# A change to a kernel

A Trainium2 kernel in Tile for eight cores. Each change is traced through the code before it is run; then its result is given, and at the end why.

## The inputs

From the reference program:

~~~python
kernel_name = 'mk_xattn_ffn_d1_seqx_r4_ac5f2b'
~~~

The reference program's inputs, by name, type and shape, before any split over the cores:

~~~text
x: bfloat16 [128, 128, 256]
ctx_1024: bfloat16 [128, 128, 256]
L0_xattn_Wq: bfloat16 [256, 256]
L0_xattn_bq: bfloat16 [256]
L0_xattn_Wkv: bfloat16 [256, 512]
L0_xattn_bkv: bfloat16 [512]
L0_xattn_Wo: bfloat16 [256, 256]
L0_xattn_bo: bfloat16 [256]
L0_ffn_w_router: bfloat16 [256]
L0_ffn_w_block: bfloat16 [256, 256]
~~~

## The kernel

This version passes the check below.

~~~python
import concourse.bass as bass
import concourse.tile as tile
from concourse import mybir
from concourse.libnrt import ArmIdentity
from concourse.kernels.custom_comms.operand import get_peer_info
BF = mybir.dt.bfloat16
FH = mybir.dt.float16
F32 = mybir.dt.float32
ACTF = mybir.ActivationFunctionType
ALU = mybir.AluOpType
AX = mybir.AxisListType
ET = mybir.EngineType
NB = 16
GROUPS = [2, 2, 4, 4, 4]
PIECES = [8, 4, 4]
GELU_AFTER = {0: 12}
def input_shard_spec():
    return {}
def kernel(tc, ins, outs):
    nc = tc.nc
    x, ctx = ins["x"], ins["ctx_1024"]
    out = outs[0]
    const = tc.alloc_tile_pool(name="const", bufs=1)
    big = tc.alloc_tile_pool(name="big", bufs=1)
    work = tc.alloc_tile_pool(name="work", bufs=2)
    small = tc.alloc_tile_pool(name="small", bufs=4)
    ps_s = tc.alloc_tile_pool(name="ps_s", bufs=2, space=bass.MemoryType.PSUM)
    ps_a = tc.alloc_tile_pool(name="ps_a", bufs=4, space=bass.MemoryType.PSUM)
    pid_x = nc.sync.partition_id()
    pid_c = nc.scalar.partition_id()
    x_sb = big.tile([128, NB, 256], BF, name="x_sb")
    c_sb = big.tile([128, NB, 256], BF, name="c_sb")
    wq = const.tile([128, 2, 256], BF, name="wq")
    wkv = const.tile([128, 2, 512], BF, name="wkv")
    wo = const.tile([128, 2, 256], BF, name="wo")
    wb = const.tile([128, 2, 256], BF, name="wb")
    bk16 = const.tile([128, 2], BF, name="bk16")
    bv0 = const.tile([128, 256], BF, name="bv0")
    bo_bc = const.tile([128, 256], BF, name="bo_bc")
    w16 = const.tile([128, 2], BF, name="w16")
    def load_w(eng, t, name):
        eng.dma_start(out=t[:], in_=ins[name][:, :].rearrange("(k p) n -> p k n", p=128))
    starts = [sum(GROUPS[:i]) for i in range(len(GROUPS))]
    def load_x(eng, dst, src, g):
        s = slice(starts[g], starts[g] + GROUPS[g])
        p = pid_x if eng is nc.sync else pid_c
        eng.dma_start(out=dst[:, s, :],
                      in_=src[bass.ds(p * NB + starts[g], GROUPS[g]), :, :].rearrange("b t e -> t b e"))
    load_x(nc.sync, x_sb, x, 0)
    load_x(nc.scalar, c_sb, ctx, 0)
    load_w(nc.sync, wq, "L0_xattn_Wq")
    load_w(nc.scalar, wkv, "L0_xattn_Wkv")
    nc.scalar.dma_start(out=bk16[:], in_=ins["L0_xattn_bkv"][0:256].rearrange("(m p) -> p m", p=128))
    nc.vector.memset(bv0[:], 0.0)
    nc.scalar.dma_start(out=bv0[0:1, :], in_=ins["L0_xattn_bkv"][256:512].rearrange("(o n) -> o n", o=1))
    nc.sync.dma_start(out=bo_bc[:], in_=ins["L0_xattn_bo"][:].rearrange("(o n) -> o n", o=1).to_broadcast([128, 256]))
    load_w(nc.sync, wo, "L0_xattn_Wo")
    load_x(nc.sync, x_sb, x, 1)
    load_x(nc.scalar, c_sb, ctx, 1)
    nc.sync.dma_start(out=w16[:], in_=ins["L0_ffn_w_router"][:].rearrange("(k p) -> p k", p=128))
    for g in range(2, len(GROUPS)):
        load_x(nc.sync, x_sb, x, g)
        load_x(nc.sync, c_sb, ctx, g)
    load_w(nc.sync, wb, "L0_ffn_w_block")
    idf = const.tile([128, 128], F32, name="idf")
    idb = const.tile([128, 128], BF, name="idb")
    idh = const.tile([128, 128], FH, name="idh")
    msk = const.tile([128, 2], F32, name="msk")
    ones0 = const.tile([128, 128], BF, name="ones0")
    half = const.tile([128, 4], F32, name="half")
    nc.gpsimd.memset(idf[:], 0.0)
    nc.gpsimd.affine_select(out=idf[:], in_=idf[:], compare_op=ALU.not_equal, fill=1.0, base=0,
                            pattern=[[-1, 128]], channel_multiplier=1)
    nc.vector.memset(half[:], -0.5)
    nc.vector.memset(ones0[:], 0.0)
    nc.vector.memset(ones0[0:1, :], 1.0)
    nc.vector.tensor_copy(idh[:], idf[:])
    nc.vector.tensor_copy(idb[:], idf[:])
    idv = idf[:].rearrange("p (r a d) -> p a r d", r=4, a=2, d=16)
    for a in range(2):
        nc.vector.tensor_reduce(msk[:, a:a + 1], idv[:, a], axis=AX.XY, op=ALU.add)
    bk = const.tile([128, 2], F32, name="bk")
    nc.vector.tensor_copy(bk[:], bk16[:])
    wsel = const.tile([128, 2, 15], FH, name="wsel")
    wbc = const.tile([128, 2, 256], FH, name="wbc")
    avg = const.tile([128, 128], BF, name="avg")
    nc.gpsimd.memset(wsel[:], 0.0)
    nc.gpsimd.memset(avg[:], 1.0 / 256.0)
    def centre():
        pw = ps_a.tile([128, 256], F32, name="pw", tag="a")
        for k in range(2):
            nc.tensor.matmul(pw[:], lhsT=avg[:], rhs=wb[:, k, :], start=(k == 0), stop=(k == 1))
        for k in range(2):
            nc.vector.tensor_tensor(wbc[:, k, :], wb[:, k, :], pw[:], ALU.subtract)
        pr = ps_a.tile([128, 2], F32, name="pr", tag="a")
        for k in range(2):
            nc.tensor.matmul(pr[:, k:k + 1], lhsT=avg[:], rhs=w16[:, 0:1], start=True, stop=False)
            nc.tensor.matmul(pr[:, k:k + 1], lhsT=avg[:], rhs=w16[:, 1:2], start=False, stop=True)
        dw = small.tile([128, 2], F32, name="dw")
        nc.vector.tensor_tensor(dw[:], w16[:], pr[:], ALU.subtract)
        nc.vector.tensor_scalar(wsel[:, :, 7], dw[:], -64.0, None, ALU.mult)
    vps = []
    for i in range(3):
        t = const.tile([128, 8, 2, 32], BF, name=f"vpad{i}")
        nc.gpsimd.memset(t[:], 0.0)
        vps.append(t)
    x1_all = big.tile([128, NB, 256], FH, name="x1_all")
    xT_all = big.tile([128, NB, 2, 128], FH, name="xT_all")
    xb_all = big.tile([128, NB, 256], FH, name="xb_all")
    out_sb = big.tile([128, NB, 256], BF, name="out_sb")
    every = big.tile([128, 8, NB, 256], BF, name="every")
    mv2 = big.tile([128, NB, 2], F32, name="mv2")
    rstd2 = big.tile([128, NB], F32, name="rstd2")
    sm_all = big.tile([128, NB, 16], F32, name="sm_all")
    qk = {}
    st_ = {}
    exps = {}
    exd = {}
    pvd = {}
    pod = {}
    first_exp_after = {}
    def nosync(inst, prev):
        tc.add_manual_dep(inst.ins, prev.ins.name, mybir.DependencyInfo(mybir.DependencyClass.NoSync, mybir.DependencyReason.DATA),
                          reason="activation table order")
    def raw(i):
        return getattr(i, "inst", i)
    def a_ln(g):
        b0, n = starts[g], GROUPS[g]
        mv = small.tile([128, 4, 2], F32, name="mv")
        for i in range(n):
            st = small.tile([128, 6], F32, name="st")
            e = nc.vector.bn_stats(st[:], x_sb[:, b0 + i, :])
            if i == 0 and exps:
                nosync(e, exps[max(exps)])
            nc.vector.bn_aggr(mv[:, i, :], st[:])
        ve = small.tile([128, 4], F32, name="ve")
        nc.vector.tensor_scalar(ve[:, 0:n], mv[:, 0:n, 1], 1e-5, None, ALU.add)
        rstd = small.tile([128, 4], F32, name="rstd")
        nc.gpsimd.tensor_tensor(rstd[:, 0:n], ve[:, 0:n], half[:, 0:n], ALU.pow)
        nmr = small.tile([128, 4], F32, name="nmr")
        nc.vector.scalar_tensor_tensor(nmr[:, 0:n], mv[:, 0:n, 0], -1.0, rstd[:, 0:n], ALU.mult, ALU.mult)
        xn = work.tile([128, 4, 256], FH, name="xn")
        for i in range(n):
            eng = nc.vector if g == 0 else nc.gpsimd
            eng.tensor_scalar(xn[:, i, :], x_sb[:, b0 + i, :], rstd[:, i:i + 1], nmr[:, i:i + 1], ALU.mult, ALU.add)
        st_[g] = xn
    def a_tr(g):
        b0, n = starts[g], GROUPS[g]
        xn = st_[g]
        pt = ps_a.tile([128, 2, 4, 128], FH, name="pt", tag="a")
        for k in range(2):
            for i in range(n):
                nc.tensor.transpose(pt[:, k, i, :], xn[:, i, k * 128:(k + 1) * 128], idh[:])
        xnT = work.tile([128, 2, 4, 128], FH, name="xnT")
        nc.vector.tensor_copy(xnT[:, :, 0:n, :], pt[:, :, 0:n, :])
        pc = ps_a.tile([128, 2, 4, 128], BF, name="pc", tag="a")
        for k in range(2):
            for i in range(n):
                nc.tensor.transpose(pc[:, k, i, :], c_sb[:, b0 + i, k * 128:(k + 1) * 128], idb[:])
        cT = work.tile([128, 2, 4, 128], BF, name="cT")
        nc.vector.tensor_copy(cT[:, :, 0:n, :], pc[:, :, 0:n, :])
        st_[g] = (xnT, cT)
    def a_qk(g):
        n = GROUPS[g]
        xnT, cT = st_[g]
        qT = work.tile([128, 2, 4, 128], FH, name="qT")
        kT = work.tile([128, 2, 4, 128], FH, name="kT")
        for (w, rhs, dst, bias) in ((wkv, cT, kT, bk), (wq, xnT, qT, None)):
            for m in range(2):
                p = ps_a.tile([128, 4, 128], F32, name="pp", tag="a")
                for k in range(2):
                    nc.tensor.matmul(p[:, 0:n, :], lhsT=w[:, k, m * 128:(m + 1) * 128], rhs=rhs[:, k, 0:n, :],
                                     start=(k == 0), stop=(k == 1))
                if bias is None:
                    nc.scalar.copy(dst[:, m, 0:n, :], p[:, 0:n, :])
                else:
                    nc.scalar.activation(dst[:, m, 0:n, :], p[:, 0:n, :], ACTF.Identity, bias=bias[:, m:m + 1])
        kE = []
        for a in range(2):
            t = work.tile([128, 2, 4, 128], FH, name=f"kE{a}")
            eng = nc.vector if g == 0 else nc.gpsimd
            eng.tensor_scalar(t[:, :, 0:n, :], kT[:, :, 0:n, :], msk[:, a:a + 1], 0.0, ALU.mult, ALU.add)
            kE.append(t)
        for i in range(n):
            qk[starts[g] + i] = (i, cT, qT, kE)
    state = {"gelu_last": None}
    def s_scores(b):
        i, cT, qT, kE = qk[b]
        ex = work.tile([128, 4, 2, 2, 128], BF, name="ex", bufs=4)
        for u in range(2):
            sc = ps_s.tile([128, 2, 2, 2, 128], F32, name="sc")
            for m in range(2):
                for a in range(2):
                    for rl in range(2):
                        r = 2 * u + rl
                        nc.tensor.matmul(sc[:, rl, m, a, :], lhsT=kE[a][32 * r:32 * r + 32, m, i, :],
                                         rhs=qT[32 * r:32 * r + 32, m, i, :], start=True, stop=True,
                                         tile_position=(32 * r, 0))
            e = nc.scalar.activation(ex[:, 2 * u:2 * u + 2], sc[:], ACTF.Exp, scale=0.25)
            if state["gelu_last"] is not None:
                nosync(e, state["gelu_last"])
                state["gelu_last"] = None
            exps[b] = e
        exd[b] = ex
    def s_v(b):
        i, cT, qT, kE = qk[b]
        pv = ps_a.tile([128, 256], F32, name="pv", tag="a")
        nc.tensor.matmul(pv[:], lhsT=ones0[:], rhs=bv0[:], start=True, stop=False)
        for k in range(2):
            nc.tensor.matmul(pv[:], lhsT=cT[:, k, i, :], rhs=wkv[:, k, 256:512], start=False, stop=(k == 1))
        return pv
    def s_sums(b):
        ex = exd[b]
        exf = ex[:].rearrange("p r m a q -> p (r m a) q")
        pm = ps_a.tile([128, 16, 8], F32, name="pm", tag="a")
        nq = 128
        for lv in range(1 + b % 2):
            nq //= 2
            t1 = work.tile([128, 16, nq], BF, name=f"t{lv}")
            nc.vector.tensor_tensor(t1[:], exf[:, :, 0:nq], exf[:, :, nq:2 * nq], ALU.add)
            exf = t1[:]
        for j in range(nq // 8):
            nc.tensor.matmul(pm[:], lhsT=idb[:], rhs=exf[:, :, 8 * j:8 * j + 8], start=(j == 0), stop=(j == nq // 8 - 1))
        sm = sm_all[:, b, :]
        nc.vector.tensor_reduce(sm, pm[:], axis=AX.X, op=ALU.add)
        rec = small.tile([128, 2, 4, 2], F32, name="rec")
        nc.vector.reciprocal(rec[:], sm.rearrange("p (r m a) -> p m r a", r=4, m=2))
        pv = s_v(b)
        vp = vps[b % 3]
        vv = bass.AP(tensor=vp[:].tensor, offset=vp[:].offset, ap=[vp[:].ap[0], [64, 8], [48, 2], [1, 16]])
        nc.vector.tensor_tensor(vv, pv[:].rearrange("p (g a d) -> p g a d", g=8, a=2),
                                rec[:].rearrange("p m r a -> p (m r) a").unsqueeze(3).to_broadcast([128, 8, 2, 16]),
                                ALU.mult)
    def s_xb(b):
        nc.gpsimd.tensor_tensor(xb_all[:, b, :], x_sb[:, b, :], bo_bc[:], ALU.add)
    def s_av(b):
        ex = exd[b]
        vp = vps[b % 3]
        po = ps_a.tile([128, 2, 128], F32, name="po", tag="a")
        for m in range(2):
            for a in range(2):
                for r in range(4):
                    nc.tensor.matmul(po[32 * r:32 * r + 32, m, :], lhsT=vp[:, m * 4 + r, a, :],
                                     rhs=ex[:, r, m, a, :], start=(a == 0), stop=(a == 1),
                                     tile_position=(0, 32 * r))
        oT = work.tile([128, 2, 128], FH, name="oT")
        nc.scalar.copy(oT[:], po[:])
        pod[b] = oT
    def s_x1(b):
        oT = pod[b]
        p1 = ps_a.tile([128, 256], F32, name="p1", tag="a")
        nc.tensor.matmul(p1[:], lhsT=idh[:], rhs=xb_all[:, b, :], start=True, stop=False)
        for m in range(2):
            nc.tensor.matmul(p1[:], lhsT=oT[:, m, :], rhs=wo[:, m, :], start=False, stop=(m == 1))
        nc.scalar.copy(x1_all[:, b, :], p1[:])
        st = small.tile([128, 6], F32, name="st2")
        nc.vector.bn_stats(st[:], x1_all[:, b, :])
        nc.vector.bn_aggr(mv2[:, b, :], st[:])
    def s_xt(b):
        pz = ps_a.tile([128, 2, 128], FH, name="pz", tag="a")
        for k in range(2):
            nc.tensor.transpose(pz[:, k, :], x1_all[:, b, k * 128:(k + 1) * 128], idh[:])
        nc.vector.tensor_copy(xT_all[:, b], pz[:])
    def s_rstd(b0, n):
        ve = small.tile([128, 4], F32, name="ve2")
        nc.vector.tensor_scalar(ve[:, 0:n], mv2[:, b0:b0 + n, 1], 1e-5, None, ALU.add)
        nc.gpsimd.tensor_tensor(rstd2[:, b0:b0 + n], ve[:, 0:n], half[:, 0:n], ALU.pow)
    def topk(b0, n):
        pR = ps_a.tile([8, 128], F32, name="pR", tag="a")
        nc.tensor.matmul(pR[0:n, :], lhsT=rstd2[:, b0:b0 + n], rhs=idf[:], start=True, stop=True)
        rT = small.tile([8, 128], F32, name="rT")
        nc.vector.tensor_copy(rT[0:n], pR[0:n, :])
        pS = ps_a.tile([8, 128], F32, name="pS", tag="a")
        for i in range(n):
            for k in range(2):
                nc.tensor.matmul(pS[:], lhsT=wsel[:, k, 7 - i:15 - i], rhs=xT_all[:, b0 + i, k, :],
                                 start=(i == 0 and k == 0), stop=(i == n - 1 and k == 1))
        ns = small.tile([8, 128], F32, name="ns")
        nc.vector.tensor_tensor(ns[0:n], pS[0:n, :], rT[0:n], ALU.mult)
        cur = ns
        for it in range(4):
            m8 = small.tile([8, 8], F32, name="m8")
            nc.vector.max(m8[0:n], cur[0:n])
            if it < 3:
                nx = small.tile([8, 128], F32, name="nx")
                nc.vector.match_replace(nx[0:n], m8[0:n], cur[0:n], -3.0e38)
                cur = nx
        sel = small.tile([8, 128], BF, name="sel")
        nc.vector.tensor_scalar(sel[0:n], ns[0:n], m8[0:n, 7:8], None, ALU.is_lt)
        pM = ps_a.tile([128, 8], F32, name="pM", tag="a")
        nc.tensor.matmul(pM[:, 0:n], lhsT=sel[0:n, :], rhs=idb[0:n, 0:n], start=True, stop=True)
        rs = rstd2[:, b0:b0 + n]
        gs = small.tile([128, 8], F32, name="gs")
        nc.vector.tensor_tensor(gs[:, 0:n], pM[:, 0:n], rs, ALU.mult)
        us = small.tile([128, 8], F32, name="us")
        nc.vector.tensor_tensor(us[:, 0:n], rs, gs[:, 0:n], ALU.subtract)
        al = small.tile([128, 8], F32, name="al")
        nc.vector.tensor_scalar(al[:, 0:n], us[:, 0:n], 1.0, None, ALU.add)
        be = small.tile([128, 8], F32, name="be")
        nc.vector.scalar_tensor_tensor(be[:, 0:n], us[:, 0:n], -1.0, mv2[:, b0:b0 + n, 0], ALU.mult, ALU.mult)
        return gs, al, be
    def ffn(b0, j0, n, gs, al, be, after):
        last = None
        for i in range(j0, j0 + n):
            b = b0 + i
            ph = ps_a.tile([128, 256], F32, name="ph", tag="a")
            for k in range(2):
                nc.tensor.matmul(ph[:], lhsT=xT_all[:, b, k, :], rhs=wbc[:, k, :], start=(k == 0), stop=(k == 1))
            gl = work.tile([128, 256], BF, name="gl")
            last = nc.scalar.activation(gl[:], ph[:], ACTF.Gelu_apprx_tanh, scale=gs[:, i:i + 1])
            if after is not None:
                nosync(last, after)
            y = work.tile([128, 256], BF, name="y")
            nc.gpsimd.tensor_scalar(y[:], x1_all[:, b, :], al[:, i:i + 1], be[:, i:i + 1], ALU.mult, ALU.add)
            nc.vector.tensor_tensor(out_sb[:, b, :], gl[:], y[:], ALU.add)
        return last
    arms = {ArmIdentity(k, n=128).logical: ArmIdentity(k, n=128) for k in range(128)}
    def route(logical):
        return get_peer_info(arms[logical].pa, arms[logical - logical % 8].pa)
    def exchange(pi, b0, n):
        recv = cc.sems[pi]
        for arm in tc.SwitchCoreId([ET.Pool], n=128):
            r = arm.logical % 8
            if r:
                pr = route(arm.logical)
                cc.remote_dma(every[:, r, b0:b0 + n, :], out_sb[:, b0:b0 + n, :], remote_sem=recv,
                              pid=pr.peer_pid, routing_id=pr.peer_routing_id, dma_engine_mask=pr.peer_dma_mask)
            else:
                if pi == 0:
                    cc.wait_entry_barrier(synchronizes=[every[:]])
                tot = sum(bin(route(arm.logical + j).peer_dma_mask).count("1") for j in range(1, 8))
                cc.wait_inc(recv, tot, acquire=[every[:, :, b0:b0 + n, :]])
        for arm in tc.SwitchCoreId([ET.SP], n=128):
            if arm.logical % 8 == 0:
                nc.sync.dma_start(out=out[b0:b0 + n, :, :].rearrange("b t e -> t b e"), in_=out_sb[:, b0:b0 + n, :])
                for r in range(1, 8):
                    nc.sync.dma_start(out=out[r * NB + b0:r * NB + b0 + n, :, :].rearrange("b t e -> t b e"),
                                      in_=every[:, r, b0:b0 + n, :])
    pstart = [sum(PIECES[:i]) for i in range(len(PIECES))]
    with tc.collective(replica_groups=[list(range(8))], shared_outs=[every[:]], sems=len(PIECES)) as cc:
        with tc.manual_schedule(engines={ET.DVE, ET.Pool, ET.PE, ET.Activation}):
            a_ln(0)
            a_tr(0)
            a_qk(0)
        todo = {}
        for g in range(1, len(GROUPS)):
            p0, pn = starts[g - 1], GROUPS[g - 1]
            todo.setdefault(p0, []).append((a_ln, g))
            todo.setdefault(p0 + max(0, pn - 3), []).append((a_tr, g))
            todo.setdefault(p0 + pn - 1 - (pn > 2), []).append((a_qk, g))
        sel = {}
        for t in range(NB + 5):
            if t < NB:
                s_scores(t)
            if t == 1:
                centre()
            if 0 <= t - 4 < NB:
                s_xt(t - 4)
            if 0 <= t - 3 < NB:
                s_x1(t - 3)
            for f, g in todo.get(t, ()):
                f(g)
            if 0 <= t - 1 < NB:
                s_sums(t - 1)
            if 0 <= t - 2 < NB:
                s_av(t - 2)
                s_xb(t - 2)
            for pi, (b0, n) in enumerate(zip(pstart, PIECES)):
                if t - 4 == b0 + n - 1:
                    for j in range(0, n, 4):
                        s_rstd(b0 + j, min(4, n - j))
                    sel[pi] = list(topk(b0, n)) + [0]
            for pi, (b0, n) in enumerate(zip(pstart, PIECES)):
                if sel.get(pi) is not None and t >= GELU_AFTER.get(pi, NB - 1):
                    m = n if t < NB - 1 or t >= NB + 3 else 2
                    j = sel[pi][3]
                    last = ffn(b0, j, min(m, n - j), *sel[pi][:3], exps[min(t, NB - 1)])
                    sel[pi][3] += m
                    if sel[pi][3] >= n:
                        sel[pi] = None
                        exchange(pi, b0, n)
                    if t < NB - 1:
                        state["gelu_last"] = last
    for p in (ps_a, ps_s, small, work, big, const):
        p.release()
~~~

## The check

Each version is built for the chip and then run in the instruction-level simulator with its race detector on. The run must end, and the outputs must be finite and agree with the reference within bounds. A version can fail by a data race, a semaphore race, a deadlock, NaN or inf, wrong values, a read of memory that it has not written, or a refusal by the build. The simulator fills memory that was never written with NaN and refuses most reads of bytes that still belong to an earlier tile. Tile gives a tile its slot at its first write; tiles of one tag take their slots in the order in which the code first writes them, while other ready work may be reordered; a deadlock over slots is found when the kernel is built. The race detector takes semaphore waits and drains, with what follows from them, as order. Queue order serves between TensorE's matmuls and transposes, except in the row-tile case below; on another engine it does not order a compute instruction's write after an earlier compute instruction's read, whatever the distance. It also counts as data races, when nothing orders them, two engines on one PSUM bank and 32-partition quadrant, reads included; two matmuls from different row tiles of one tiling mode into one bank and quadrant; and two Pool instructions in which different Q7 cores both read or both write the same 16 partitions, the cores being counted from each operand's start partition. A wait on an engine's compute instruction covers its earlier compute instructions. Most reads of SBUF or PSUM bytes last written under another tensor's name are refused, padding included.

## Change 1, to the kernel above

~~~diff
--- before.py
+++ after.py
@@ -13,7 +13,7 @@
 NB = 16
 GROUPS = [2, 2, 4, 4, 4]
 PIECES = [8, 4, 4]
-GELU_AFTER = {0: 12}
+GELU_AFTER = {0: 13}
 def input_shard_spec():
     return {}
 def kernel(tc, ins, outs):
@@ -62,6 +62,8 @@
         load_x(nc.sync, x_sb, x, g)
         load_x(nc.sync, c_sb, ctx, g)
     load_w(nc.sync, wb, "L0_ffn_w_block")
+    ms = tc.manual_schedule(engines={ET.DVE, ET.Pool, ET.PE, ET.Activation})
+    ms.__enter__()
     idf = const.tile([128, 128], F32, name="idf")
     idb = const.tile([128, 128], BF, name="idb")
     idh = const.tile([128, 128], FH, name="idh")
@@ -74,18 +76,22 @@
     nc.vector.memset(half[:], -0.5)
     nc.vector.memset(ones0[:], 0.0)
     nc.vector.memset(ones0[0:1, :], 1.0)
+    nc.vector.tensor_copy(idb[:], idf[:])
     nc.vector.tensor_copy(idh[:], idf[:])
-    nc.vector.tensor_copy(idb[:], idf[:])
     idv = idf[:].rearrange("p (r a d) -> p a r d", r=4, a=2, d=16)
     for a in range(2):
         nc.vector.tensor_reduce(msk[:, a:a + 1], idv[:, a], axis=AX.XY, op=ALU.add)
     bk = const.tile([128, 2], F32, name="bk")
-    nc.vector.tensor_copy(bk[:], bk16[:])
     wsel = const.tile([128, 2, 15], FH, name="wsel")
     wbc = const.tile([128, 2, 256], FH, name="wbc")
     avg = const.tile([128, 128], BF, name="avg")
     nc.gpsimd.memset(wsel[:], 0.0)
     nc.gpsimd.memset(avg[:], 1.0 / 256.0)
+    vps = []
+    for i in range(3):
+        t = const.tile([128, 8, 2, 32], BF, name=f"vpad{i}")
+        nc.gpsimd.memset(t[:], 0.0)
+        vps.append(t)
     def centre():
         pw = ps_a.tile([128, 256], F32, name="pw", tag="a")
         for k in range(2):
@@ -99,11 +105,6 @@
         dw = small.tile([128, 2], F32, name="dw")
         nc.vector.tensor_tensor(dw[:], w16[:], pr[:], ALU.subtract)
         nc.vector.tensor_scalar(wsel[:, :, 7], dw[:], -64.0, None, ALU.mult)
-    vps = []
-    for i in range(3):
-        t = const.tile([128, 8, 2, 32], BF, name=f"vpad{i}")
-        nc.gpsimd.memset(t[:], 0.0)
-        vps.append(t)
     x1_all = big.tile([128, NB, 256], FH, name="x1_all")
     xT_all = big.tile([128, NB, 2, 128], FH, name="xT_all")
     xb_all = big.tile([128, NB, 256], FH, name="xb_all")
@@ -124,71 +125,88 @@
                           reason="activation table order")
     def raw(i):
         return getattr(i, "inst", i)
-    def a_ln(g):
+    def a_ln(g, part=None):
         b0, n = starts[g], GROUPS[g]
+        if part == 1:
+            return a_xn(g)
         mv = small.tile([128, 4, 2], F32, name="mv")
         for i in range(n):
             st = small.tile([128, 6], F32, name="st")
             e = nc.vector.bn_stats(st[:], x_sb[:, b0 + i, :])
-            if i == 0 and exps:
+            if exps:
                 nosync(e, exps[max(exps)])
             nc.vector.bn_aggr(mv[:, i, :], st[:])
         ve = small.tile([128, 4], F32, name="ve")
         nc.vector.tensor_scalar(ve[:, 0:n], mv[:, 0:n, 1], 1e-5, None, ALU.add)
         rstd = small.tile([128, 4], F32, name="rstd")
         nc.gpsimd.tensor_tensor(rstd[:, 0:n], ve[:, 0:n], half[:, 0:n], ALU.pow)
+        st_[g] = (mv, rstd)
+        if part is None:
+            a_xn(g)
+    def a_xn(g):
+        b0, n = starts[g], GROUPS[g]
+        mv, rstd = st_[g]
         nmr = small.tile([128, 4], F32, name="nmr")
         nc.vector.scalar_tensor_tensor(nmr[:, 0:n], mv[:, 0:n, 0], -1.0, rstd[:, 0:n], ALU.mult, ALU.mult)
         xn = work.tile([128, 4, 256], FH, name="xn")
         for i in range(n):
-            eng = nc.vector if g == 0 else nc.gpsimd
+            eng = nc.vector if g <= 1 else nc.gpsimd
             eng.tensor_scalar(xn[:, i, :], x_sb[:, b0 + i, :], rstd[:, i:i + 1], nmr[:, i:i + 1], ALU.mult, ALU.add)
         st_[g] = xn
-    def a_tr(g):
+    def a_tr(g, part=None):
         b0, n = starts[g], GROUPS[g]
-        xn = st_[g]
-        pt = ps_a.tile([128, 2, 4, 128], FH, name="pt", tag="a")
-        for k in range(2):
+        if part != 1:
+            xn = st_[g]
+            pt = ps_a.tile([128, 2, 4, 128], FH, name="pt", tag="a")
+            for k in range(2):
+                for i in range(n):
+                    nc.tensor.transpose(pt[:, k, i, :], xn[:, i, k * 128:(k + 1) * 128], idh[:])
+            xnT = work.tile([128, 2, 4, 128], FH, name="xnT")
+            nc.vector.tensor_copy(xnT[:, :, 0:n, :], pt[:, :, 0:n, :])
+            st_[g, "x"] = xnT
+        if part != 0:
+            pc = ps_a.tile([128, 2, 4, 128], BF, name="pc", tag="a")
+            for k in range(2):
+                for i in range(n):
+                    nc.tensor.transpose(pc[:, k, i, :], c_sb[:, b0 + i, k * 128:(k + 1) * 128], idb[:])
+            cT = work.tile([128, 2, 4, 128], BF, name="cT", bufs=3)
+            nc.vector.tensor_copy(cT[:, :, 0:n, :], pc[:, :, 0:n, :])
+            st_[g, "c"] = cT
+    def a_qk(g, part=None):
+        n = GROUPS[g]
+        if part != 1:
+            qT = work.tile([128, 2, 4, 128], FH, name="qT", bufs=3)
+        if part != 0:
+            kT = work.tile([128, 2, 4, 128], FH, name="kT")
+        for z in range(2):
+            if part == 1 - z or part is None:
+                w, rhs = (wkv, wq)[z], st_[g, "cx"[z]]
+                for m in range(2):
+                    p = ps_a.tile([128, 4, 128], F32, name="pp", tag="a")
+                    for k in range(2):
+                        nc.tensor.matmul(p[:, 0:n, :], lhsT=w[:, k, m * 128:(m + 1) * 128], rhs=rhs[:, k, 0:n, :],
+                                         start=(k == 0), stop=(k == 1))
+                    if z == 1:
+                        nc.scalar.copy(qT[:, m, 0:n, :], p[:, 0:n, :])
+                    else:
+                        nc.scalar.activation(kT[:, m, 0:n, :], p[:, 0:n, :], ACTF.Identity, bias=bk[:, m:m + 1])
+        if part != 0:
+            kE = []
+            for a in range(2):
+                t = work.tile([128, 2, 4, 128], FH, name=f"kE{a}", bufs=3)
+                eng = nc.vector if g <= 1 else nc.gpsimd
+                eng.tensor_scalar(t[:, :, 0:n, :], kT[:, :, 0:n, :], msk[:, a:a + 1], 0.0, ALU.mult, ALU.add)
+                kE.append(t)
+            st_[g, "k"] = kE
+        if part != 1:
             for i in range(n):
-                nc.tensor.transpose(pt[:, k, i, :], xn[:, i, k * 128:(k + 1) * 128], idh[:])
-        xnT = work.tile([128, 2, 4, 128], FH, name="xnT")
-        nc.vector.tensor_copy(xnT[:, :, 0:n, :], pt[:, :, 0:n, :])
-        pc = ps_a.tile([128, 2, 4, 128], BF, name="pc", tag="a")
-        for k in range(2):
-            for i in range(n):
-                nc.tensor.transpose(pc[:, k, i, :], c_sb[:, b0 + i, k * 128:(k + 1) * 128], idb[:])
-        cT = work.tile([128, 2, 4, 128], BF, name="cT")
-        nc.vector.tensor_copy(cT[:, :, 0:n, :], pc[:, :, 0:n, :])
-        st_[g] = (xnT, cT)
-    def a_qk(g):
-        n = GROUPS[g]
-        xnT, cT = st_[g]
-        qT = work.tile([128, 2, 4, 128], FH, name="qT")
-        kT = work.tile([128, 2, 4, 128], FH, name="kT")
-        for (w, rhs, dst, bias) in ((wkv, cT, kT, bk), (wq, xnT, qT, None)):
-            for m in range(2):
-                p = ps_a.tile([128, 4, 128], F32, name="pp", tag="a")
-                for k in range(2):
-                    nc.tensor.matmul(p[:, 0:n, :], lhsT=w[:, k, m * 128:(m + 1) * 128], rhs=rhs[:, k, 0:n, :],
-                                     start=(k == 0), stop=(k == 1))
-                if bias is None:
-                    nc.scalar.copy(dst[:, m, 0:n, :], p[:, 0:n, :])
-                else:
-                    nc.scalar.activation(dst[:, m, 0:n, :], p[:, 0:n, :], ACTF.Identity, bias=bias[:, m:m + 1])
-        kE = []
-        for a in range(2):
-            t = work.tile([128, 2, 4, 128], FH, name=f"kE{a}")
-            eng = nc.vector if g == 0 else nc.gpsimd
-            eng.tensor_scalar(t[:, :, 0:n, :], kT[:, :, 0:n, :], msk[:, a:a + 1], 0.0, ALU.mult, ALU.add)
-            kE.append(t)
-        for i in range(n):
-            qk[starts[g] + i] = (i, cT, qT, kE)
+                qk[starts[g] + i] = (i, st_[g, "c"], qT, st_[g, "k"])
     state = {"gelu_last": None}
     def s_scores(b):
         i, cT, qT, kE = qk[b]
         ex = work.tile([128, 4, 2, 2, 128], BF, name="ex", bufs=4)
         for u in range(2):
-            sc = ps_s.tile([128, 2, 2, 2, 128], F32, name="sc")
+            sc = ps_s.tile([128, 2, 2, 2, 128], F32, name="sc", tag="sc")
             for m in range(2):
                 for a in range(2):
                     for rl in range(2):
@@ -232,7 +250,8 @@
                                 rec[:].rearrange("p m r a -> p (m r) a").unsqueeze(3).to_broadcast([128, 8, 2, 16]),
                                 ALU.mult)
     def s_xb(b):
-        nc.gpsimd.tensor_tensor(xb_all[:, b, :], x_sb[:, b, :], bo_bc[:], ALU.add)
+        e = nc.gpsimd.tensor_tensor(xb_all[:, b, :], x_sb[:, b, :], bo_bc[:], ALU.add)
+        nosync(e, exps[max(exps)])
     def s_av(b):
         ex = exd[b]
         vp = vps[b % 3]
@@ -265,18 +284,22 @@
         ve = small.tile([128, 4], F32, name="ve2")
         nc.vector.tensor_scalar(ve[:, 0:n], mv2[:, b0:b0 + n, 1], 1e-5, None, ALU.add)
         nc.gpsimd.tensor_tensor(rstd2[:, b0:b0 + n], ve[:, 0:n], half[:, 0:n], ALU.pow)
-    def topk(b0, n):
-        pR = ps_a.tile([8, 128], F32, name="pR", tag="a")
-        nc.tensor.matmul(pR[0:n, :], lhsT=rstd2[:, b0:b0 + n], rhs=idf[:], start=True, stop=True)
-        rT = small.tile([8, 128], F32, name="rT")
-        nc.vector.tensor_copy(rT[0:n], pR[0:n, :])
-        pS = ps_a.tile([8, 128], F32, name="pS", tag="a")
+    def topk(b0, n, pool):
+        if pool is ps_s:
+            buf = pool.tile([128, 2, 512], F32, name="tk", tag="sc")
+            pR, pS = buf[0:8, 0, 0:128], buf[0:8, 1, 0:128]
+        else:
+            buf = pool.tile([8, 2, 128], F32, name="tk", tag="a")
+            pR, pS = buf[:, 0, :], buf[:, 1, :]
+        nc.tensor.matmul(pR[0:n], lhsT=rstd2[:, b0:b0 + n], rhs=idf[:], start=True, stop=True)
         for i in range(n):
             for k in range(2):
-                nc.tensor.matmul(pS[:], lhsT=wsel[:, k, 7 - i:15 - i], rhs=xT_all[:, b0 + i, k, :],
+                nc.tensor.matmul(pS, lhsT=wsel[:, k, 7 - i:15 - i], rhs=xT_all[:, b0 + i, k, :],
                                  start=(i == 0 and k == 0), stop=(i == n - 1 and k == 1))
+        rT = small.tile([8, 128], F32, name="rT")
+        nc.vector.tensor_copy(rT[0:n], pR[0:n])
         ns = small.tile([8, 128], F32, name="ns")
-        nc.vector.tensor_tensor(ns[0:n], pS[0:n, :], rT[0:n], ALU.mult)
+        nc.vector.tensor_tensor(ns[0:n], pS[0:n], rT[0:n], ALU.mult)
         cur = ns
         for it in range(4):
             m8 = small.tile([8, 8], F32, name="m8")
@@ -287,7 +310,12 @@
                 cur = nx
         sel = small.tile([8, 128], BF, name="sel")
         nc.vector.tensor_scalar(sel[0:n], ns[0:n], m8[0:n, 7:8], None, ALU.is_lt)
-        pM = ps_a.tile([128, 8], F32, name="pM", tag="a")
+        return sel
+    def topk2(b0, n, sel, pool):
+        if pool is ps_s:
+            pM = pool.tile([128, 2, 512], F32, name="pM", tag="sc")[:, 0, 0:8]
+        else:
+            pM = pool.tile([128, 8], F32, name="pM", tag="a")[:]
         nc.tensor.matmul(pM[:, 0:n], lhsT=sel[0:n, :], rhs=idb[0:n, 0:n], start=True, stop=True)
         rs = rstd2[:, b0:b0 + n]
         gs = small.tile([128, 8], F32, name="gs")
@@ -299,15 +327,18 @@
         be = small.tile([128, 8], F32, name="be")
         nc.vector.scalar_tensor_tensor(be[:, 0:n], us[:, 0:n], -1.0, mv2[:, b0:b0 + n, 0], ALU.mult, ALU.mult)
         return gs, al, be
-    def ffn(b0, j0, n, gs, al, be, after):
+    def ffn(b0, j0, n, gs, al, be, after, pool):
         last = None
         for i in range(j0, j0 + n):
             b = b0 + i
-            ph = ps_a.tile([128, 256], F32, name="ph", tag="a")
+            if pool is ps_s:
+                ph = pool.tile([128, 2, 512], F32, name="ph", tag="sc")[:, 0, 0:256]
+            else:
+                ph = pool.tile([128, 256], F32, name="ph", tag="a")[:]
             for k in range(2):
-                nc.tensor.matmul(ph[:], lhsT=xT_all[:, b, k, :], rhs=wbc[:, k, :], start=(k == 0), stop=(k == 1))
+                nc.tensor.matmul(ph, lhsT=xT_all[:, b, k, :], rhs=wbc[:, k, :], start=(k == 0), stop=(k == 1))
             gl = work.tile([128, 256], BF, name="gl")
-            last = nc.scalar.activation(gl[:], ph[:], ACTF.Gelu_apprx_tanh, scale=gs[:, i:i + 1])
+            last = nc.scalar.activation(gl[:], ph, ACTF.Gelu_apprx_tanh, scale=gs[:, i:i + 1])
             if after is not None:
                 nosync(last, after)
             y = work.tile([128, 256], BF, name="y")
@@ -336,23 +367,32 @@
                 for r in range(1, 8):
                     nc.sync.dma_start(out=out[r * NB + b0:r * NB + b0 + n, :, :].rearrange("b t e -> t b e"),
                                       in_=every[:, r, b0:b0 + n, :])
+    ms.__exit__(None, None, None)
     pstart = [sum(PIECES[:i]) for i in range(len(PIECES))]
     with tc.collective(replica_groups=[list(range(8))], shared_outs=[every[:]], sems=len(PIECES)) as cc:
         with tc.manual_schedule(engines={ET.DVE, ET.Pool, ET.PE, ET.Activation}):
-            a_ln(0)
-            a_tr(0)
-            a_qk(0)
+            a_ln(0, 0)
+            a_tr(0, 1)
+            a_ln(0, 1)
+            nc.vector.tensor_copy(bk[:], bk16[:])
+            a_qk(0, 1)
+            a_tr(0, 0)
+            a_qk(0, 0)
+            a_ln(1)
+            a_tr(1, 1)
+            a_tr(1, 0)
+            a_qk(1)
         todo = {}
-        for g in range(1, len(GROUPS)):
-            p0, pn = starts[g - 1], GROUPS[g - 1]
-            todo.setdefault(p0, []).append((a_ln, g))
-            todo.setdefault(p0 + max(0, pn - 3), []).append((a_tr, g))
-            todo.setdefault(p0 + pn - 1 - (pn > 2), []).append((a_qk, g))
-        sel = {}
-        for t in range(NB + 5):
+        for g in range(2, len(GROUPS)):
+            p0 = starts[g]
+            todo.setdefault(max(0, p0 - 4), []).append((a_ln, g))
+            todo.setdefault(max(1, p0 - 3), []).append((a_tr, g))
+            todo.setdefault(max(1, p0 - 2), []).append((a_qk, g))
+        st2 = {}
+        for t in range(NB + 6):
             if t < NB:
                 s_scores(t)
-            if t == 1:
+            if t == 3:
                 centre()
             if 0 <= t - 4 < NB:
                 s_xt(t - 4)
@@ -365,19 +405,23 @@
             if 0 <= t - 2 < NB:
                 s_av(t - 2)
                 s_xb(t - 2)
+            pool = ps_s if t >= NB else ps_a
             for pi, (b0, n) in enumerate(zip(pstart, PIECES)):
-                if t - 4 == b0 + n - 1:
+                end = b0 + n - 1
+                late = end < NB - 1
+                if t == end + 4 + late:
                     for j in range(0, n, 4):
                         s_rstd(b0 + j, min(4, n - j))
-                    sel[pi] = list(topk(b0, n)) + [0]
-            for pi, (b0, n) in enumerate(zip(pstart, PIECES)):
-                if sel.get(pi) is not None and t >= GELU_AFTER.get(pi, NB - 1):
+                    st2[pi] = topk(b0, n, pool)
+                if t == end + 5 + late - (not late):
+                    st2[pi] = list(topk2(b0, n, st2[pi], pool)) + [0]
+                if t >= end + 5 + late - (not late) and t >= GELU_AFTER.get(pi, NB - 1) and st2[pi] is not None:
                     m = n if t < NB - 1 or t >= NB + 3 else 2
-                    j = sel[pi][3]
-                    last = ffn(b0, j, min(m, n - j), *sel[pi][:3], exps[min(t, NB - 1)])
-                    sel[pi][3] += m
-                    if sel[pi][3] >= n:
-                        sel[pi] = None
+                    j = st2[pi][3]
+                    last = ffn(b0, j, min(m, n - j), *st2[pi][:3], exps[min(t, NB - 1)], pool)
+                    st2[pi][3] += m
+                    if st2[pi][3] >= n:
+                        st2[pi] = None
                         exchange(pi, b0, n)
                     if t < NB - 1:
                         state["gelu_last"] = last
~~~

### Trace

1. The hunks, in order.
- `GELU_AFTER` goes from 12 to 13.
- A hand-entered `ms = tc.manual_schedule(...)` surrounds the constant setup. `idb` and `idh` swap, the `bk` copy leaves, and the `vps` memsets move up.
- `a_ln`, `a_tr` and `a_qk` gain `part`. `a_xn` is split off, and results go under `st_[g,"x"]`, `"c"` and `"k"`. `cT`, `qT`, `kE0` and `kE1` get 3 buffers. Group 1 moves from Pool to DVE for `xn` and `kE`.
- `a_ln` and `s_xb` add more `nosync` edges.
- `topk` is split in two. `pR` and `pS` share one tile, and the pool is either `ps_a` or `ps_s` (tag "sc").
- `ffn` takes the pool as an argument.
- The prologue covers groups 0 and 1, `todo` starts at group 2, `centre` runs at t=3, and piece timing changes over `range(NB + 6)`.

2. Setup. DVE order is `half`, `ones0`, `ones0[0:1]`, `idb`, `idh`, `msk`. Both copies read `idf`, which Pool writes earlier in the text. The `vps` memsets precede every `s_sums` write. The block opened by `ms.__enter__()` closes before the collective opens, so the two manual blocks never nest. The rest of the span only defines functions and allocates tiles.

3. Does `bk` have a writer before ACT reads it? `nc.vector.tensor_copy(bk[:], bk16[:])` stands before `a_qk(0, 1)`, whose `bias=bk[:, m:m + 1]` is the first reader. It writes the whole [128, 2] tile, so the question closes.

4. Prologue by hand.
- `a_ln(0, 0)` stores `(mv, rstd)`.
- `a_tr(0, 1)` skips the x half and stores `st_[0,"c"]`, leaving `st_[0]` alone.
- `a_ln(0, 1)` calls `a_xn`, which unpacks the pair and stores `xn`.
- `a_qk(0, 1)`: for z=0 the test `part == 1 - z` is 1 == 1, so `wkv` with "c" fills `kT`; z=1 is skipped. `kE` is made.
- `a_tr(0, 0)` stores "x".
- `a_qk(0, 0)`: only z=1 runs, filling `qT`, and then `qk[0..1]` is set from "c" and "k".
- Group 1 runs with `part=None`, so both z run.

Every name is bound before use.

5. Can the prologue lock on slots? Tag "a" has 4 slots and sees pc, pp, pp, pt, pp, pp, then pt, pc and four pp. Tile five (a pp) needs pc, whose reader, the `cT` copy, is earlier in the text. Tile six needs the first K pp, read by an earlier ACT op. DVE meets `kE` (waiting on ACT) before the `xnT` copy (waiting on PE), and PE has the K matmuls before the `pt` transposes. All four engines follow one text order, and the readers of each reused slot stand earlier in it, so the earliest unfinished instruction can always proceed. `st` uses exactly 4 buffers for 2+2 blocks.

6. Loop slots. `todo` puts group 2 at t=0,1,2, group 3 at 4,5,6 and group 4 at 8,9,10. Scores for blocks 4, 8 and 12 come at t=4, 8 and 12, after `qk` is filled. With 3 buffers, group 3's `cT` at t=5 replaces group 0's, last read by `s_v(1)` at t=2. Group 4's at t=9 replaces group 1's, last read by `s_v(3)` at t=4. `qT` and `kE` of group 3 at t=6 replace group 0's, last read at t=1; group 4's at t=10 replace group 1's, last read at t=3. `xn` of group 2 at t=0 replaces group 0's, read in the prologue. In each case all old accessors come earlier in the text.

7. Do the new `nosync` edges form a cycle? `a_ln(2)` at t=0 points back to `exps[0]`, already made by `s_scores(0)`. `s_xb` first runs at t=2 with `exps[2]`, and at t=16 and 17 uses `exps[15]`. The GELU at t=13 points to `exps[13]`, and exp 14 points to that GELU. All edges run forward in the text, so there is no cycle.

8. `topk` for piece 0 (end 7, late): t=12, pool `ps_a`. The tile [8,2,128] F32 is 1024 bytes in one bank, holding `pR` at columns 0–127 and `pS` at 128–255. Does the `start=True` of `pS` destroy `pR`? The Trainium skill's PSUM page says `first_mm` clears written-bits over the bank but not data. `pR` is a complete single matmul by then, so its data stands. `pS` accumulates 16 matmuls with one start and no other matmul in the tile between them.

9. Does DVE read `pR` while PE still writes `pS` in that bank? The `rT` copy now stands after the whole `pS` loop, and Tile orders any same-bank pair of two engines within a tensor. With `ps_s`, `pR` lies in bank 0 and `pS` in bank 1 of a 4096-byte tile, the same size as `sc`. No collision remains.

10. PSUM total: `ps_s` is 2×2 banks and `ps_a` 4×1, making 8. Tag "sc" after t=15 has tk at 16, pM and ph, ph at 17, ph, ph at 18, then tk, pM and four ph at 19. Two slots suffice, since each tile's readers precede the tile two places on; `ph` is 256 columns of one bank.

11. Timing. `late` for piece 0: rstd/topk at 12, `topk2` at 7+6=13, `ffn` at 13 with m=8, then exchange. Piece 1 (end 11): topk at 16, `topk2` at 17, `ffn` of 2 at 17 and 2 at 18, exchange. Piece 2 (end 15): topk at 19, `topk2` at 15+5−1=19, `ffn` at 19 with m=4, exchange. Later trips find `None`. `s_xt(7)` ran at t=11, `s_xt(11)` at t=15, and `s_xt(15)` at t=19 precedes `topk`. `s_x1(15)` at t=18 fills `mv2`. `centre` at t=3 writes `wsel` and `wbc` before t=12. `sel` outlives one trip, with 4 buffers.

12. Legality and exchange. The DVE `tensor_scalar` with [128,1] fp32 pointers for group 1 is a plain SBUF form on matching partitions. No Pool operand reaches PSUM. Exchanges run in the order 0, 1, 2, each with its own `cc.sems[pi]`, after all its `out_sb` blocks are written.

13. Forecast: a pass. The riskiest new access is `pR` sharing a bank with `pS`; it closes because `nc.vector.tensor_copy(rT[0:n], pR[0:n])` follows the loop and `first_mm` leaves data in place. What doubt remains lies in the scheduler's handling of slots around the hand-entered manual block.

Verdict before the run: it passes the check (chance of passing: 83 in 100).

### Result

The version passed the check.

## Why change 1 passed

A near version deadlocked:

~~~text
concourse.bass_interp.DeadlockException: Deadlock detected!
Tile cT_382 (needed by I-383, InstTensorCopy from kernel.py::173) is waiting for a slot of tag 'cT' (without tag= or offset=, a tile's tag is its name) of pool 'work' (bufs=2); all of that tag's slots are held by cT_206, cT_264.
If the tiles on a line above must be live at the same time, raise bufs= for their tag or give some of them another tag.
Core 0, ins I-427, InstMatmult from kernel.py::187 deadlocked waiting for instruction I-383, InstTensorCopy from kernel.py::173 to complete in instruction I-427
[cut]
~~~

From that version to this one:

~~~diff
--- before.py
+++ after.py
@@ -170,5 +170,5 @@
                 for i in range(n):
                     nc.tensor.transpose(pc[:, k, i, :], c_sb[:, b0 + i, k * 128:(k + 1) * 128], idb[:])
-            cT = work.tile([128, 2, 4, 128], BF, name="cT")
+            cT = work.tile([128, 2, 4, 128], BF, name="cT", bufs=3)
             nc.vector.tensor_copy(cT[:, :, 0:n, :], pc[:, :, 0:n, :])
             st_[g, "c"] = cT
@@ -176,5 +176,5 @@
         n = GROUPS[g]
         if part != 1:
-            qT = work.tile([128, 2, 4, 128], FH, name="qT")
+            qT = work.tile([128, 2, 4, 128], FH, name="qT", bufs=3)
         if part != 0:
             kT = work.tile([128, 2, 4, 128], FH, name="kT")
@@ -194,5 +194,5 @@
             kE = []
             for a in range(2):
-                t = work.tile([128, 2, 4, 128], FH, name=f"kE{a}")
+                t = work.tile([128, 2, 4, 128], FH, name=f"kE{a}", bufs=3)
                 eng = nc.vector if g <= 1 else nc.gpsimd
                 eng.tensor_scalar(t[:, :, 0:n, :], kT[:, :, 0:n, :], msk[:, a:a + 1], 0.0, ALU.mult, ALU.add)
~~~

The riskiest place is the slot for group 2's `cT`. The prologue already fills two: groups 0 and 1, matching `cT_206` and `cT_264` in the near version's message. `todo` puts `a_tr` of group 2 at `max(1, p0 - 3)` = 1 and `a_qk` at `max(1, p0 - 2)` = 2. Group 0's `cT` is read last by `s_v(1)`, in `s_sums(1)` at t=2, which the code writes after that `a_qk`.

With two buffers `cT_382` waits for `s_v(1)`. Likely the cycle closes through tag "a": the `pv` tile of `s_v(1)` may be first written only after group 2's first `pp`, and that `pp` is written by a matmul reading the missing `cT` (I-427 waiting on I-383). The rule is the check's: tiles of one tag are first written in code order.

`bufs=3` on `cT` gives group 2 a free slot. Group 3's at t=5 then replaces group 0's, last read at t=2; group 4's at t=9 replaces group 1's, last read at t=4.

The kernel before the change lived with two: its `a_tr(2)` ran at t=2 but `a_qk(2)` at t=3, after `s_v(1)`, so `pv` did not queue behind that `pp`.

The trace in hindsight. Step 6 decided it: it counts the three `cT` buffers and dates the last reads of the replaced tiles at t=2 and t=4, and the recount agrees. It leaves unsaid that with two buffers group 2's copy at t=1 would wait for `s_v(1)` at t=2, which the code writes after the `a_qk` that reads that copy; this is the near version's deadlock. Three details are false, none of which bears on the result. Step 5 gives group 1's first tiles of tag "a" as pt, pc, but `a_tr(1, 1)` stands before `a_tr(1, 0)`, so the order is pc, pt. Step 4 says that group 1 runs with `part=None`, which holds for `a_ln(1)` and `a_qk(1)` but not for the two `a_tr` calls. Step 2 says that the rest of the span only defines functions and allocates tiles, but the Pool memsets of `wsel` and `avg` stand there too. Step 13 calls the shared `pR`/`pS` bank the riskiest access; that reasoning holds, but the near failure lay in the slots. Its remaining doubt, "the scheduler's handling of slots around the hand-entered manual block", rested on a guess and is settled by the pass for the build and simulator. A chip run is not run.

To carry over. When a change moves producers earlier than the last readers of an older tile of the same tag, count the tiles live at that trip against `bufs`, and check whether those readers must queue, through another tag's first-write order, behind work that needs the new tile.
